# Two-pass fused graph layer and GRU kernel: ordering of the double-buffered feature splits in the second pass

A Trainium2 kernel in raw Bass, reviewed for correctness before it was run.

## The reference

~~~python
import numpy as np
import jax
import jax.numpy as jnp
def _softmax(x, axis=-1):
    return jax.nn.softmax(x, axis=axis)
def _gelu(x):
    return jax.nn.gelu(x, approximate=True)
def _silu(x):
    return jax.nn.silu(x)
def _sigmoid(x):
    return jax.nn.sigmoid(x)
def _layernorm(x, axis=-1, eps=1e-05):
    m = jnp.mean(x, axis=axis, keepdims=True)
    v = jnp.var(x, axis=axis, keepdims=True)
    return (x - m) / jnp.sqrt(v + eps)
def _scatter_add(tgt, idx, src, axis=0):
    return tgt.at[idx].add(src)
def _segment_sum(src, seg, n):
    return jax.ops.segment_sum(src, seg, n)
kernel_name = 'mk_adj_resnorm_d2_adj_r2_b7542e'
def setup_inputs(seed: int=0):
    np.random.seed(seed)
    _w = jnp.asarray
    def _rec_inputs():
        import jax
        import jax.numpy as jnp
        _gk = jax.random.key(seed)
        x = -0.000929 + 1 * jax.random.normal(jax.random.fold_in(_gk, 1), (8192, 128), jnp.float32)
        _w = (1.0 + jnp.arange(8192, dtype=jnp.float32)) ** (-0.5)
        _w = _w / _w.mean()
        _pij = jnp.clip(0.000488281 * _w[:, None] * _w[None, :], 0.0, 1.0)
        _a = jax.random.uniform(jax.random.fold_in(_gk, 2), (8192, 8192)) < _pij
        _a = jnp.logical_or(_a, jnp.eye(8192, dtype=bool))
        _af = _a.astype(jnp.float32)
        _af = _af * jax.random.uniform(jax.random.fold_in(_gk, 3), (8192, 8192), jnp.float32, 0.05, 1)
        adj = _af
        return (x, adj)
    x, adj = _rec_inputs()
    def _L0_gnn_setup():
        import jax, jax.numpy as jnp
        import numpy as np
        EPS = 1e-06
        key = jax.random.key(seed)
        k1, k2, k3 = jax.random.split(key, 3)
        N, F_IN, F_OUT = (4096, 128, 128)
        x = jax.random.normal(k1, (N, F_IN), dtype=jnp.float32)
        adj = jax.random.uniform(k2, (N, N), dtype=jnp.float32)
        stdv = 1.0 / np.sqrt(F_OUT)
        weight = jax.random.uniform(k3, (F_IN, F_OUT), dtype=jnp.float32, minval=-stdv, maxval=stdv)
        return {'x': x, 'adj': adj, 'weight': weight}
    _L0_gnn_all = _L0_gnn_setup()
    _L0_gnn_in = {k: v for k, v in _L0_gnn_all.items() if k in ('weight',)}
    del _L0_gnn_all
    def _L1_gnn_setup():
        import jax, jax.numpy as jnp
        import numpy as np
        N, DIM = (8192, 128)
        def _gru_cell(x, h, W_ih, W_hh, b_ih, b_hh):
            gi = x @ W_ih.T + b_ih
            gh = h @ W_hh.T + b_hh
            i_r, i_z, i_n = jnp.split(gi, 3, axis=-1)
            h_r, h_z, h_n = jnp.split(gh, 3, axis=-1)
            r = jax.nn.sigmoid(i_r + h_r)
            z = jax.nn.sigmoid(i_z + h_z)
            n = jnp.tanh(i_n + r * h_n)
            return (1.0 - z) * n + z * h
        key = jax.random.key(seed)
        ks = jax.random.split(key, 8)
        states = jax.random.normal(ks[0], (N, DIM), dtype=jnp.float32)
        adj = jax.random.uniform(ks[1], (N, N), dtype=jnp.float32)
        s = 1.0 / np.sqrt(DIM)
        W_msg = jax.random.uniform(ks[2], (DIM, DIM), minval=-s, maxval=s, dtype=jnp.float32)
        b_msg = jax.random.uniform(ks[3], (DIM,), minval=-s, maxval=s, dtype=jnp.float32)
        W_ih = jax.random.uniform(ks[4], (3 * DIM, DIM), minval=-s, maxval=s, dtype=jnp.float32)
        W_hh = jax.random.uniform(ks[5], (3 * DIM, DIM), minval=-s, maxval=s, dtype=jnp.float32)
        b_ih = jax.random.uniform(ks[6], (3 * DIM,), minval=-s, maxval=s, dtype=jnp.float32)
        b_hh = jax.random.uniform(ks[7], (3 * DIM,), minval=-s, maxval=s, dtype=jnp.float32)
        return {'states': states, 'adj': adj, 'W_msg': W_msg, 'b_msg': b_msg, 'W_ih': W_ih, 'W_hh': W_hh, 'b_ih': b_ih, 'b_hh': b_hh}
    _L1_gnn_all = _L1_gnn_setup()
    _L1_gnn_in = {k: v for k, v in _L1_gnn_all.items() if k in ('W_msg', 'b_msg', 'W_ih', 'W_hh', 'b_ih', 'b_hh')}
    del _L1_gnn_all
    return {'x': x, 'adj': adj, 'L0_gnn_weight': _L0_gnn_in['weight'], 'L1_gnn_W_msg': _L1_gnn_in['W_msg'], 'L1_gnn_b_msg': _L1_gnn_in['b_msg'], 'L1_gnn_W_ih': _L1_gnn_in['W_ih'], 'L1_gnn_W_hh': _L1_gnn_in['W_hh'], 'L1_gnn_b_ih': _L1_gnn_in['b_ih'], 'L1_gnn_b_hh': _L1_gnn_in['b_hh']}
def reference(x, adj, L0_gnn_weight, L1_gnn_W_msg, L1_gnn_b_msg, L1_gnn_W_ih, L1_gnn_W_hh, L1_gnn_b_ih, L1_gnn_b_hh):
    import jax
    import jax.numpy as jnp
    def _L0_gnn_ref(x, adj, weight):
        import jax, jax.numpy as jnp
        import numpy as np
        EPS = 1e-06
        N = adj.shape[0]
        a_tilde = adj + jnp.eye(N, dtype=adj.dtype)
        d_inv_sqrt = jax.lax.rsqrt(jnp.sum(adj, axis=1) + EPS)
        adj_norm = d_inv_sqrt[:, None] * a_tilde * d_inv_sqrt[None, :]
        support = x @ weight
        return adj_norm @ support
    def _L1_gnn_ref(states, adj, W_msg, b_msg, W_ih, W_hh, b_ih, b_hh):
        import jax, jax.numpy as jnp
        import numpy as np
        N, DIM = (8192, 128)
        def _gru_cell(x, h, W_ih, W_hh, b_ih, b_hh):
            gi = x @ W_ih.T + b_ih
            gh = h @ W_hh.T + b_hh
            i_r, i_z, i_n = jnp.split(gi, 3, axis=-1)
            h_r, h_z, h_n = jnp.split(gh, 3, axis=-1)
            r = jax.nn.sigmoid(i_r + h_r)
            z = jax.nn.sigmoid(i_z + h_z)
            n = jnp.tanh(i_n + r * h_n)
            return (1.0 - z) * n + z * h
        agg = adj @ states
        msg = jax.nn.relu(agg @ W_msg.T + b_msg)
        return _gru_cell(msg, states, W_ih, W_hh, b_ih, b_hh)
    x = _layernorm(x + _L0_gnn_ref(x, adj, L0_gnn_weight), axis=-1)
    x = _layernorm(x + _L1_gnn_ref(x, adj, L1_gnn_W_msg, L1_gnn_b_msg, L1_gnn_W_ih, L1_gnn_W_hh, L1_gnn_b_ih, L1_gnn_b_hh), axis=-1)
    return x
_drawn_inputs = setup_inputs
def setup_inputs(seed=0):
    import zlib
    import numpy as np
    out = dict(_drawn_inputs(seed))
    spreads = {}
    factors = {'L1_gnn_b_msg': 8.0, 'L1_gnn_b_ih': 3.22, 'L1_gnn_b_hh': 5.087}
    for name, (base, spread) in spreads.items():
        noise = np.random.default_rng([zlib.crc32(name.encode()), seed]).standard_normal(out[name].shape)
        drawn = base * np.exp(spread * noise) if base else spread * noise
        out[name] = jnp.asarray(drawn.astype(out[name].dtype))
    for name, factor in factors.items():
        out[name] = (out[name] * factor).astype(out[name].dtype)
    return out
~~~

## The kernel before

This version failed with a data race:

~~~text
RaceCondition: Single-core race (core 0)
WRITE(f0) without proper synchronization with prior op READ(f0) which is PE instruction #894, but this WRITE is only synchronized with PE instructions through #892.
Prior Instruction I-2903 :  PE Matmult out=[dt.float32@bank0_set:[[512, 128], [1, 512]]] in=[dt.float32r@lo_set:[[8192, 128], [1, 512]], dt.float32r@f0_set:[[2048, 128], [1, 128]]] start_tensor_calc=False stop_tensor_calc=False tile_size=(128, 128) tile_position=(0, 0) 
Current Instruction I-8380 : ACT Activation out=[dt.float32r@f0_set:[[2048, 128], [256, 4], [1, 128]]] in=[dt.float32@feat0_set+7168:[[8192, 128], [1, 512]], 0, 1, 0] func=ActivationFunctionType.Copy  update:S[hi_ready]++1
~~~

~~~python
import concourse.bass as bass
from concourse import mybir
from contextlib import ExitStack
def gnn_resnorm_kernel(nc, adj_blocks, x_t, x, w0, wmsg_t, b_msg, wih_t, whh_t, b_ih, b_hh, out):
    f32, f32r = mybir.dt.float32, mybir.dt.float32r
    ALU, ACT = mybir.AluOpType, mybir.ActivationFunctionType
    D = 128
    N = x.shape[0]
    W = 512
    NT = N // W
    KC = W // 128
    LN_EPS, DEG_EPS = 1e-5, 1e-6
    def depth(k):
        return min(k, 2 if k <= 9 else 1)
    def kept_tile(i, k):
        return i <= k <= i + 2 and k - i <= depth(k)
    def early(i, k):
        return k < i or kept_tile(i, k)
    RING1 = [0, 1, 2, 3, 10, 11, 12]
    KEEP = [4, 5, 6, 7, 8, 9]
    def panel_order(P):
        low = list(range(P))
        far = [k for k in range(P + 1, NT) if not kept_tile(P, k)]
        kept = [k for k in range(P, NT) if kept_tile(P, k)]
        head, tail = low[:max(0, P - 2)], low[max(0, P - 2):]
        mixed = sorted([((j + 0.5) / len(head), 0, k) for j, k in enumerate(head)] +
                       [((j + 0.5) / len(far), 1, k) for j, k in enumerate(far)])
        body = [k for _, _, k in mixed]
        cut = max(0, min(len(body), 11 - len(kept)))
        return body[:cut] + kept + body[cut:] + tail
    T1 = [(P, k) for P in range(NT) for k in panel_order(P)]
    at1 = {t: n for n, t in enumerate(T1)}
    slot_of1, before1, loads1 = [], [], []
    held = {}
    count = {s: 0 for s in RING1 + KEEP}
    ring_n = 0
    for n, (P, k) in enumerate(T1):
        if kept_tile(P, k):
            s = min((s for s in KEEP if s not in held or T1[held[s]][1] < P),
                    key=lambda s: held.get(s, -1))
        else:
            s = RING1[ring_n % len(RING1)]
            ring_n += 1
        slot_of1.append(s)
        before1.append(held.get(s))
        count[s] += 1
        loads1.append(count[s])
        held[s] = n
    lower_at, burst_rows = {}, {}
    products = []
    for P in range(NT):
        products += [(P, k) for k in range(P)]
        burst_rows[P] = [i for i in range(P + 1) if kept_tile(i, P)]
        products += [(i, P) for i in burst_rows[P]]
    product_no = {t: n + 1 for n, t in enumerate(products)}
    first_product = {i: min((t for t in products if t[0] == i), key=lambda t: product_no[t]) for i in range(NT)}
    final_product = {i: max((t for t in products if t[0] == i), key=lambda t: product_no[t]) for i in range(NT)}
    evict_order = sorted(range(NT), key=lambda i: (final_product[i][1] if final_product[i][1] >= i else i, -i))
    evict_no = {i: n + 1 for n, i in enumerate(evict_order)}
    NACC = 4
    whole = [i for i in range(NT) if all(early(i, k) for k in range(NT))]
    rows2 = [i for i in range(NT - 1, -1, -1) if i not in whole]
    rows3 = [15, 0, 14, 1, 13, 2, 12, 3, 11, 4, 10, 5, 9, 6, 8, 7]
    T2 = [(i, k) for i in rows2 for k in range(NT - 1, -1, -1) if not early(i, k)]
    N2 = len(T2)
    end2 = {i: max(n for n, t in enumerate(T2) if t[0] == i) for i in rows2}
    start2 = {i: min(n for n, t in enumerate(T2) if t[0] == i) for i in rows2}
    T2 += [(i, k) for i in rows3 for k in range(NT - 1, -1, -1) if early(i, k)]
    NN = len(T2)
    end3 = {i: max(n for n in range(N2, NN) if T2[n][0] == i) for i in rows3}
    start3 = {i: min(n for n in range(N2, NN) if T2[n][0] == i) for i in rows3}
    gru_at, g = {}, -100
    for i in rows3:
        g = max(end3[i], g + 9)
        gru_at[i] = g
    TAIL = 18
    norm_rows = whole[::-1] + rows2
    norm_no = {i: q for q, i in enumerate(norm_rows)}
    gru_no = {i: q for q, i in enumerate(rows3)}
    def normed_row(n, d):
        return next((i for i in rows2 if end2[i] + d == n), None)
    def gru_row(n, d):
        return next((i for i in rows3 if gru_at[i] + d == n), None)
    RING2, RING3 = [0, 1, 2, 3], [0, 1, 2, 3, 13, 14]
    slot_of2, before2, loads2 = [], [], []
    held2, count2 = {}, {s: count.get(s, 0) for s in RING3}
    for n in range(NN):
        if n < N2:
            s = RING2[n % 4]
        else:
            first = (N2 % 4)
            order = [(first + j) % 4 for j in range(4)] + [13, 14]
            s = order[(n - N2) % 6]
        slot_of2.append(s)
        before2.append(held2.get(s))
        count2[s] += 1
        loads2.append(count2[s])
        held2[s] = n
    NHI = 3
    x_rows = x.rearrange("(t p) f -> p t f", p=128)
    out_rows = out.rearrange("(t p) f -> p t f", p=128)
    ctx = ExitStack()
    with ctx:
        def sb(name, shape, dt=f32, at=ctx):
            return at.enter_context(nc.sbuf_tensor(name, shape, dt))
        def sem(name):
            return ctx.enter_context(nc.semaphore(name))
        part = sb("part", [128, N])
        with ExitStack() as s:
            kept = sb("kept", [128, 8, KC, W], at=s)
        x1s = sb("x1s", [128, N // 128, 2, D], f32r)
        with ExitStack() as s:
            colsum = sb("colsum", [128, 2, KC, W], at=s)
            spare = sb("spare", [128, 1, KC, W], at=s)
        hi = sb("hi", [128, NHI, KC, W], f32r)
        with ExitStack() as s:
            feat0 = sb("feat0", [128, N // 128, D], at=s)
        tall = sb("tall", [128, W])
        xin = sb("xin", [128, 2, KC, D])
        with ExitStack() as s:
            more = sb("more", [128, 2, KC, W], at=s)
        more_lo = sb("more_lo", [128, 2, KC, W], f32r)
        x1t = sb("x1t", [128, 2, W])
        msgt = sb("msgt", [128, W])
        gr = sb("gr", [128, W])
        gz = sb("gz", [128, W])
        with ExitStack() as s:
            ring = sb("ring", [128, 4, KC, W], at=s)
        lo = sb("lo", [128, 4, KC, W], f32r)
        with ExitStack() as s:
            csum = sb("csum", [128, 2, W], at=s)
            xt = sb("xt", [128, 2, W], at=s)
        with ExitStack() as s:
            f0 = sb("f0", [128, 2, KC, 2, D], f32r, at=s)
        gn = sb("gn", [128, W])
        newt = sb("newt", [128, W])
        sb("gap", [128, 2, W])
        y = sb("y", [128, 2, KC, D])
        stats = sb("stats", [128, 2, KC, 6])
        mv = sb("mv", [128, 2, KC, 2])
        var = sb("var", [128, 2, KC, 1])
        rstd = sb("rstd", [128, 2, KC, 1])
        dege = sb("dege", [128, KC])
        dinv = sb("dinv", [128, N // 128])
        mhalf = sb("mhalf", [128, KC])
        eps_ln = sb("eps_ln", [128, KC, 1])
        ones = sb("ones", [128, 1])
        ident = sb("ident", [128, 128])
        identr = sb("identr", [128, 128], f32r)
        w0_s = sb("w0_s", [128, D])
        wmsg_s = sb("wmsg_s", [128, D])
        wih_s = sb("wih_s", [128, 3 * D])
        whh_s = sb("whh_s", [128, 3 * D])
        bmsg_s = sb("bmsg_s", [128, 1])
        bih_s = sb("bih_s", [128, 3])
        bhh_s = sb("bhh_s", [128, 3])
        brz = sb("brz", [128, 2])
        weights = [(w0_s[:, :], w0), (wmsg_s[:, :], wmsg_t), (wih_s[:, :], wih_t), (whh_s[:, :], whh_t),
                   (bmsg_s[:, :], b_msg), (bih_s[:, :], b_ih), (bhh_s[:, :], b_hh)]
        NW = len(weights)
        bank = [ctx.enter_context(nc.psum_tensor(f"bank{i}", [128, W], f32)) for i in range(8)]
        p_supp, p_deg = bank[6], bank[7]
        acc0, acc1, tr = (bank[0], bank[7]), (bank[6], bank[1]), (bank[4], bank[5])
        p_x, p_rows, p_r, p_z, p_in, p_hn = bank[4], bank[5], bank[0], bank[7], bank[2], bank[3]
        def raw(s):
            if s < 4:
                return ring[:, s]
            if s < 12:
                return kept[:, s - 4]
            return spare[:, 0] if s == 12 else more[:, s - 13]
        def low(n):
            s = slot_of2[n]
            return lo[:, s] if s < 4 else more_lo[:, s - 13]
        slot_in = [sem(f"slot_in{s}") for s in range(15)]
        xt_in = [sem(f"xt_in{s}") for s in range(2)]
        xin_in = [sem(f"xin_in{s}") for s in range(2)]
        stored = [sem(f"stored{s}") for s in range(2)]
        weights_in = sem("weights_in")
        consts, zeroed = sem("consts"), sem("zeroed")
        sum_done, csum_ready, deg_done, deg_ready, dinv_ready = (
            sem("sum_done"), sem("csum_ready"), sem("deg_done"), sem("deg_ready"), sem("dinv_ready"))
        supp_done, feat0_ready, prod_done, evicted = (
            sem("supp_done"), sem("feat0_ready"), sem("prod_done"), sem("evicted"))
        hi_ready, lo_ready, tile_done = sem("hi_ready"), sem("lo_ready"), sem("tile_done")
        first_done, tall_ready, turned = sem("first_done"), sem("tall_ready"), sem("turned")
        y_ready, stats_ready, var_ready, veps_ready, rstd_ready = (
            sem("y_ready"), sem("stats_ready"), sem("var_ready"), sem("veps_ready"), sem("rstd_ready"))
        x1_ready, x1_hi_ready, x1_whole, spilled = (
            sem("x1_ready"), sem("x1_hi_ready"), sem("x1_whole"), sem("spilled"))
        agg_ready, x1t_done, x1t_ready = sem("agg_ready"), sem("x1t_done"), sem("x1t_ready")
        msg_done, msg_ready, gates_done, rz_ready = (
            sem("msg_done"), sem("msg_ready"), sem("gates_done"), sem("rz_ready"))
        nmul_done, npre_ready, n_ready = sem("nmul_done"), sem("npre_ready"), sem("n_ready")
        diff_done, new_ready, rows_done = sem("diff_done"), sem("new_ready"), sem("rows_done")
        out_ready = sem("out_ready")
        block = ctx.enter_context(nc.Block())
        @block.sync
        def _(sp):
            def load(s, i, k):
                P, Q, rows = i // 2, k // 2, (i % 2) * W
                for h in range(2):
                    src = adj_blocks[P * 8 + (P - Q) % 8, 2 * (k % 2) + h, :, :, rows:rows + W]
                    sp.dma_start(raw(s)[:, 2 * h:2 * h + 2, :], src).then_inc(slot_in[s], 16)
            def load_xt(P):
                if P >= 2:
                    sp.wait_ge(supp_done, P - 1)
                sp.dma_start(xt[:, P % 2, :], x_t[:, P * W:(P + 1) * W]).then_inc(xt_in[P % 2], 16)
            def slot_free1(m):
                sp.wait_ge(sum_done, m + 1)
                if early(*T1[m]):
                    sp.wait_ge(prod_done, product_no[T1[m]])
            for n, (P, k) in enumerate(T1):
                if before1[n] is not None:
                    slot_free1(before1[n])
                s = slot_of1[n]
                load(s, P, k)
                if n % NT == 1 and P == 0:
                    load_xt(0)
                if n % NT == 9 and P + 1 < NT:
                    load_xt(P + 1)
            for n, (i, k) in enumerate(T2):
                s = slot_of2[n]
                if before2[n] is not None:
                    sp.wait_ge(tile_done, before2[n] + 1)
                elif s in held:
                    slot_free1(held[s])
                else:
                    sp.wait_ge(lo_ready, N2)
                load(s, i, k)
        @block.tensor
        def _(pe):
            def support(P):
                pe.wait_ge(xt_in[P % 2], (P // 2) * 16 + 16)
                if P:
                    pe.wait_ge(feat0_ready, P)
                for c in range(KC):
                    mm = pe.matmul(p_supp[:, c * D:(c + 1) * D], xt[:, P % 2, c * 128:(c + 1) * 128], w0_s[:, :],
                                   start=True, stop=True)
                mm.then_inc(supp_done, 1)
            def degrees(P):
                pe.wait_ge(csum_ready, P + 1)
                if P:
                    pe.wait_ge(deg_ready, P)
                for b in range(KC):
                    for j in range(2):
                        mm = pe.matmul(p_deg[:, b:b + 1], csum[:, j, b * 128:(b + 1) * 128], ones[:, :],
                                       start=j == 0, stop=j == 1)
                mm.then_inc(deg_done, 1)
            def product(i, k):
                n = at1[(i, k)]
                first = first_product[i] == (i, k)
                if first and i >= NACC:
                    pe.wait_ge(evicted, evict_no[i - NACC])
                pe.wait_ge(slot_in[slot_of1[n]], loads1[n] * 32)
                tile = raw(slot_of1[n])
                for c in range(KC):
                    mm = pe.matmul(bank[i % NACC][:, :], feat0[:, k * KC + c, :], tile[:, c, :],
                                   start=first and c == 0, stop=final_product[i] == (i, k) and c == KC - 1,
                                   skip_group_check=True)
                mm.then_inc(prod_done, 1)
            def burst(P):
                pe.wait_ge(feat0_ready, P + 1)
                if first_product[P] != (P, P):
                    add_self(P)
                for i in burst_rows[P]:
                    product(i, P)
                if first_product[P] == (P, P):
                    add_self(P)
            def add_self(P):
                for c in range(KC):
                    pe.matmul(bank[P % NACC][:, c * 128:(c + 1) * 128], feat0[:, P * KC + c, :], ident[:, :],
                              start=False, stop=False, skip_group_check=True)
            pe.wait_ge(consts, 2)
            pe.wait_ge(zeroed, 4)
            pe.wait_ge(weights_in, NW * 16)
            support(0)
            for P in range(NT):
                for k in range(max(0, P - 2)):
                    product(P, k)
                degrees(P)
                for k in range(max(0, P - 2), P):
                    product(P, k)
                burst(P)
                if P + 1 < NT:
                    support(P + 1)
            def layer(n, stationary, acc, start, stop):
                for c in range(KC):
                    fh, fl = stationary(c)
                    ah, al = hi[:, n % NHI, c, :], low(n)[:, c, :]
                    pe.matmul(acc[:, :], fh, ah, start=start and c == 0, stop=False, skip_group_check=True)
                    pe.matmul(acc[:, :], fh, al, start=False, stop=False, skip_group_check=True)
                    mm = pe.matmul(acc[:, :], fl, ah, start=False, stop=stop and c == KC - 1, skip_group_check=True)
                return mm
            def layer0(n):
                i, k = T2[n]
                j = rows2.index(i)
                pe.wait_ge(lo_ready, n + 1)
                if n == start2[i] and j == 1:
                    pe.wait_ge(deg_ready, NT)
                if n == start2[i] and j >= 2:
                    pe.wait_ge(tall_ready, j - 1)
                mm = layer(n, lambda c: (f0[:, n % 2, c, 0, :], f0[:, n % 2, c, 1, :]), acc0[j % 2],
                           n == start2[i], n == end2[i])
                if n == end2[i]:
                    mm.then_inc(first_done, 1)
            def layer1(n):
                i, k = T2[n]
                if n >= N2:
                    j = len(rows2) + rows3.index(i)
                    begin, stop = n == start3[i], n == end3[i]
                    pe.wait_ge(lo_ready, n + 1)
                else:
                    j = rows2.index(i)
                    begin, stop = n == start2[i], n == end2[i]
                if begin and j == 1:
                    pe.wait_ge(evicted, NT)
                if begin and 2 <= j < len(rows2) + 2:
                    pe.wait_ge(spilled, j - 1)
                if begin and j >= len(rows2) + 2:
                    pe.wait_ge(agg_ready, j - len(rows2) - 1)
                pe.wait_ge(x1_whole, norm_no[k] + 1)
                layer(n, lambda c: (x1s[:, k * KC + c, 0, :], x1s[:, k * KC + c, 1, :]), acc1[j % 2],
                      begin, stop).then_inc(tile_done, 1)
            def turn(i):
                q = norm_no[i]
                if i in whole:
                    pe.wait_ge(evicted, evict_no[i])
                else:
                    pe.wait_ge(tall_ready, rows2.index(i) + 1)
                if q >= 2:
                    pe.wait_ge(y_ready, q - 1)
                for c in range(KC):
                    of = part[:, i * W + c * 128:i * W + (c + 1) * 128] if i in whole else tall[:, c * 128:(c + 1) * 128]
                    mm = pe.transpose(tr[q % 2][:, c * D:(c + 1) * D], of, ident[:, :])
                mm.then_inc(turned, 1)
            def x1t_step(i):
                g = gru_no[i]
                if g == 0:
                    pe.wait_ge(y_ready, NT)
                else:
                    pe.wait_ge(msg_ready, g)
                for c in range(KC):
                    pe.matmul(p_x[:, c * 128:(c + 1) * 128], x1s[:, i * KC + c, 0, :], identr[:, :], start=True, stop=False,
                              skip_group_check=True)
                    mm = pe.matmul(p_x[:, c * 128:(c + 1) * 128], x1s[:, i * KC + c, 1, :], identr[:, :], start=False,
                                   stop=True, skip_group_check=True)
                mm.then_inc(x1t_done, 1)
            def msg_step(i):
                g = gru_no[i]
                pe.wait_ge(agg_ready, g + 1)
                pe.wait_ge(x1t_ready, g + 1)
                pe.matmul(p_x[:, :], wmsg_s[:, :], tall[:, :], start=True, stop=True).then_inc(msg_done, 1)
                h = x1t[:, g % 2, :]
                if g:
                    pe.wait_ge(npre_ready, g)
                pe.matmul(p_r[:, :], whh_s[:, 0:D], h, start=True, stop=False)
                pe.matmul(p_z[:, :], whh_s[:, D:2 * D], h, start=True, stop=False)
                pe.matmul(p_hn[:, :], whh_s[:, 2 * D:3 * D], h, start=True, stop=True)
            def gates_step(i):
                g = gru_no[i]
                pe.wait_ge(msg_ready, g + 1)
                pe.matmul(p_r[:, :], wih_s[:, 0:D], msgt[:, :], start=False, stop=True)
                pe.matmul(p_z[:, :], wih_s[:, D:2 * D], msgt[:, :], start=False, stop=True)
                pe.matmul(p_in[:, :], wih_s[:, 2 * D:3 * D], msgt[:, :], start=True, stop=True).then_inc(gates_done, 1)
            def rows_step(i):
                g = gru_no[i]
                pe.wait_ge(new_ready, g + 1)
                if g:
                    pe.wait_ge(out_ready, g)
                for c in range(KC):
                    mm = pe.transpose(p_rows[:, c * D:(c + 1) * D], newt[:, c * 128:(c + 1) * 128], ident[:, :])
                mm.then_inc(rows_done, 1)
            layer0(0)
            for i in whole[::-1][:2]:
                turn(i)
            layer0(1)
            layer1(0)
            for i in whole[::-1][2:]:
                turn(i)
            for n in range(1, NN + TAIL):
                if 2 <= n < N2:
                    layer0(n)
                i = normed_row(n, 1)
                if i is not None:
                    turn(i)
                if n < NN:
                    layer1(n)
                i = gru_row(n, 1)
                if i is not None:
                    x1t_step(i)
                i = gru_row(n, 3)
                if i is not None:
                    msg_step(i)
                i = gru_row(n, 5)
                if i is not None:
                    gates_step(i)
                i = gru_row(n, 11)
                if i is not None:
                    rows_step(i)
        @block.scalar
        def _(act):
            for dst, src in weights:
                act.dma_start(dst, src).then_inc(weights_in, 16)
            def feature(P):
                act.wait_ge(deg_done, P + 1)
                act.activation(dege[:, :], p_deg[:, 0:KC], ACT.Copy, bias=DEG_EPS).then_inc(deg_ready, 1)
                act.wait_ge(supp_done, P + 1)
                act.wait_ge(dinv_ready, P + 1)
                for c in range(KC):
                    ins = act.activation(feat0[:, P * KC + c, :], p_supp[:, c * D:(c + 1) * D], ACT.Copy,
                                         scale=dinv[:, P * KC + c:P * KC + c + 1])
                ins.then_inc(feat0_ready, 1)
            def evict(i):
                act.wait_ge(prod_done, product_no[final_product[i]])
                act.activation(part[:, i * W:(i + 1) * W], bank[i % NACC][:, :], ACT.Copy).then_inc(evicted, 1)
            def split_hi(n):
                i, k = T2[n]
                act.wait_ge(slot_in[slot_of2[n]], loads2[n] * 32)
                if n < 2:
                    act.wait_ge(csum_ready, 15 + n)
                elif n == 2:
                    act.wait_ge(prod_done, product_no[T1[held[12]]] if early(*T1[held[12]]) else 1)
                else:
                    act.wait_ge(tile_done, n - NHI + 1)
                ins = act.activation(hi[:, n % NHI], raw(slot_of2[n]), ACT.Copy)
                if n < N2:
                    if n == 0:
                        act.wait_ge(feat0_ready, NT)
                    ins = act.activation(f0[:, n % 2, :, 0, :], feat0[:, k * KC:(k + 1) * KC, :], ACT.Copy)
                ins.then_inc(hi_ready, 1)
            def x1_hi(i):
                q = norm_no[i]
                act.wait_ge(x1_ready, q + 1)
                act.activation(x1s[:, i * KC:(i + 1) * KC, 0, :], y[:, q % 2], ACT.Copy).then_inc(x1_hi_ready, 1)
            def spill(i):
                j = rows2.index(i)
                act.wait_ge(tile_done, end2[i] + 1)
                act.wait_ge(tall_ready, j + 1)
                act.activation(part[:, i * W:(i + 1) * W], acc1[j % 2][:, :], ACT.Copy).then_inc(spilled, 1)
            def x1t_step(i):
                g = gru_no[i]
                act.wait_ge(x1t_done, g + 1)
                if g >= 2:
                    act.wait_ge(new_ready, g - 1)
                act.activation(x1t[:, g % 2, :], p_x[:, :], ACT.Copy).then_inc(x1t_ready, 1)
            def msg_step(i):
                act.wait_ge(msg_done, gru_no[i] + 1)
                act.activation(msgt[:, :], p_x[:, :], ACT.Relu, bias=bmsg_s[:, 0:1]).then_inc(msg_ready, 1)
            def rz_step(i):
                act.wait_ge(gates_done, gru_no[i] + 1)
                act.activation(gr[:, :], p_r[:, :], ACT.Sigmoid, bias=brz[:, 0:1])
                act.activation(gz[:, :], p_z[:, :], ACT.Sigmoid, bias=brz[:, 1:2], scale=-1.0).then_inc(rz_ready, 1)
            def n_step(i):
                act.wait_ge(npre_ready, gru_no[i] + 1)
                act.activation(gn[:, :], gn[:, :], ACT.Tanh, bias=bih_s[:, 2:3]).then_inc(n_ready, 1)
            for P in range(NT):
                feature(P)
                if P < NT - 1:
                    for i in evict_order:
                        if max(final_product[i][1], i) == P:
                            evict(i)
            split_hi(0)
            split_hi(1)
            for i in evict_order:
                if max(final_product[i][1], i) == NT - 1:
                    evict(i)
            split_hi(2)
            for i in whole[::-1]:
                x1_hi(i)
            for n in range(3, NN + TAIL):
                if n < NN:
                    split_hi(n)
                i = normed_row(n, 3)
                if i is not None:
                    spill(i)
                i = normed_row(n, 5)
                if i is not None:
                    x1_hi(i)
                i = gru_row(n, 5)
                if i is not None:
                    x1t_step(i)
                i = gru_row(n, 6)
                if i is not None:
                    msg_step(i)
                i = gru_row(n, 9)
                if i is not None:
                    rz_step(i)
                i = gru_row(n, 11)
                if i is not None:
                    n_step(i)
        @block.vector
        def _(dve):
            dve.memset(ones[:, :], 1.0).then_inc(zeroed, 1)
            dve.memset(mhalf[:, :], -0.5).then_inc(zeroed, 1)
            dve.memset(eps_ln[:, :, :], LN_EPS).then_inc(zeroed, 1)
            dve.wait_ge(consts, 2)
            dve.tensor_copy(identr[:, :], ident[:, :])
            dve.wait_ge(weights_in, NW * 16)
            dve.tensor_tensor(brz[:, 0:1], bih_s[:, 0:1], bhh_s[:, 0:1], ALU.add)
            dve.scalar_tensor_tensor(brz[:, 1:2], bih_s[:, 1:2], -1.0, bhh_s[:, 1:2], ALU.mult, ALU.subtract)\
               .then_inc(zeroed, 1)
            def flat(tile):
                return tile.rearrange("p c r -> p (c r)")
            for P in range(NT):
                cs = flat(colsum[:, P % 2])
                for t in range(1, NT):
                    n = P * NT + t
                    if t == 1:
                        dve.wait_ge(slot_in[slot_of1[n - 1]], loads1[n - 1] * 32)
                        if P >= 2:
                            dve.wait_ge(csum_ready, P - 1)
                        a = flat(raw(slot_of1[n - 1]))
                    else:
                        dve.wait_ge(sum_done, n)
                        a = cs
                    dve.wait_ge(slot_in[slot_of1[n]], loads1[n] * 32)
                    dve.tensor_tensor(cs, a, flat(raw(slot_of1[n])), ALU.add).then_inc(sum_done, 2 if t == 1 else 1)
                dve.wait_ge(sum_done, (P + 1) * NT)
                if P:
                    dve.wait_ge(deg_done, P)
                dve.tensor_tensor(csum[:, :, :], colsum[:, P % 2, 0:2, :], colsum[:, P % 2, 2:4, :], ALU.add)\
                   .then_inc(csum_ready, 1)
            def split_lo(n):
                i, k = T2[n]
                dve.wait_ge(hi_ready, n + 1)
                ins = dve.tensor_tensor(flat(low(n)), flat(raw(slot_of2[n])), flat(hi[:, n % NHI]).bitcast(f32),
                                        ALU.subtract)
                if n < N2:
                    ins = dve.tensor_tensor(f0[:, n % 2, :, 1, :], feat0[:, k * KC:(k + 1) * KC, :],
                                            f0[:, n % 2, :, 0, :].bitcast(f32), ALU.subtract)
                ins.then_inc(lo_ready, 1)
            def norm_stats(at, src):
                for c in range(KC):
                    ins = dve.bn_stats(stats[:, at % 2, c, :], src(c))
                ins.then_inc(stats_ready, 1)
                dve.wait_ge(stats_ready, at + 1)
                for c in range(KC):
                    ins = dve.bn_aggr(mv[:, at % 2, c, :], stats[:, at % 2, c, :])
                ins.then_inc(var_ready, 1)
            def normalize(at, src, dst):
                dve.wait_ge(rstd_ready, at + 1)
                for c in range(KC):
                    ins = dve.tensor_scalar(dst(c), src(c), mv[:, at % 2, c, 0:1], rstd[:, at % 2, c, :],
                                            ALU.subtract, ALU.mult)
                return ins
            def tall_step(i):
                j = rows2.index(i)
                dve.wait_ge(first_done, j + 1)
                if norm_no[i] > len(whole):
                    dve.wait_ge(turned, norm_no[i])
                dve.tensor_tensor(tall[:, :], part[:, i * W:(i + 1) * W], acc0[j % 2][:, :], ALU.add)\
                   .then_inc(tall_ready, 1)
            def row_step(i):
                q = norm_no[i]
                dve.wait_ge(turned, q + 1)
                dve.wait_ge(xin_in[q % 2], (q // 2) * 16 + 16)
                for c in range(KC):
                    ins = dve.scalar_tensor_tensor(y[:, q % 2, c, :], tr[q % 2][:, c * D:(c + 1) * D],
                                                   dinv[:, i * KC + c:i * KC + c + 1], xin[:, q % 2, c, :],
                                                   ALU.mult, ALU.add)
                ins.then_inc(y_ready, 1)
                dve.wait_ge(y_ready, q + 1)
                norm_stats(q, lambda c: y[:, q % 2, c, :])
            def x1_step(i):
                q = norm_no[i]
                normalize(q, lambda c: y[:, q % 2, c, :], lambda c: y[:, q % 2, c, :]).then_inc(x1_ready, 1)
            def x1_lo(i):
                q = norm_no[i]
                dve.wait_ge(x1_hi_ready, q + 1)
                dve.tensor_tensor(x1s[:, i * KC:(i + 1) * KC, 1, :], y[:, q % 2],
                                  x1s[:, i * KC:(i + 1) * KC, 0, :].bitcast(f32), ALU.subtract).then_inc(x1_whole, 1)
            def agg_step(i):
                g = gru_no[i]
                acc = acc1[(len(rows2) + g) % 2]
                dve.wait_ge(tile_done, end3[i] + 1)
                if g:
                    dve.wait_ge(msg_done, g)
                if i in whole:
                    ins = dve.tensor_copy(tall[:, :], acc[:, :])
                else:
                    dve.wait_ge(spilled, rows2.index(i) + 1)
                    ins = dve.tensor_tensor(tall[:, :], part[:, i * W:(i + 1) * W], acc[:, :], ALU.add)
                ins.then_inc(agg_ready, 1)
            def npre_step(i):
                g = gru_no[i]
                dve.wait_ge(rz_ready, g + 1)
                if g:
                    dve.wait_ge(diff_done, 2 * g)
                dve.scalar_tensor_tensor(gn[:, :], p_hn[:, :], bhh_s[:, 2:3], gr[:, :], ALU.add, ALU.mult)\
                   .then_inc(nmul_done, 1)
                dve.wait_ge(nmul_done, g + 1)
                dve.tensor_tensor(gn[:, :], gn[:, :], p_in[:, :], ALU.add).then_inc(npre_ready, 1)
            def new_step(i):
                g = gru_no[i]
                h = x1t[:, g % 2, :]
                dve.wait_ge(n_ready, g + 1)
                if g:
                    dve.wait_ge(rows_done, g)
                dve.tensor_tensor(newt[:, :], h, gn[:, :], ALU.subtract).then_inc(diff_done, 1)
                dve.wait_ge(diff_done, 2 * g + 1)
                dve.tensor_tensor(newt[:, :], newt[:, :], gz[:, :], ALU.mult).then_inc(diff_done, 1)
                dve.wait_ge(diff_done, 2 * g + 2)
                dve.scalar_tensor_tensor(newt[:, :], h, 2.0, newt[:, :], ALU.mult, ALU.subtract).then_inc(new_ready, 1)
            def out_stats(i):
                g = gru_no[i]
                dve.wait_ge(rows_done, g + 1)
                norm_stats(NT + g, lambda c: p_rows[:, c * D:(c + 1) * D])
            def out_step(i):
                g = gru_no[i]
                if g >= 2:
                    dve.wait_ge(stored[g % 2], (g // 2) * 16)
                normalize(NT + g, lambda c: p_rows[:, c * D:(c + 1) * D], lambda c: y[:, g % 2, c, :])\
                    .then_inc(out_ready, 1)
            first = whole[::-1]
            split_lo(0)
            split_lo(1)
            row_step(first[0])
            if len(first) > 1:
                row_step(first[1])
            x1_step(first[0])
            x1_lo(first[0])
            for a, b in zip(first[1:], first[2:]):
                row_step(b)
                x1_step(a)
                x1_lo(a)
            if len(first) > 1:
                x1_step(first[-1])
                x1_lo(first[-1])
            for n in range(2, NN + TAIL):
                if n < NN:
                    split_lo(n)
                i = normed_row(n, 2)
                if i is not None:
                    tall_step(i)
                i = normed_row(n, 3)
                if i is not None:
                    row_step(i)
                i = normed_row(n, 4)
                if i is not None:
                    x1_step(i)
                i = normed_row(n, 5)
                if i is not None:
                    x1_lo(i)
                i = gru_row(n, 3)
                if i is not None:
                    agg_step(i)
                i = gru_row(n, 9)
                if i is not None:
                    npre_step(i)
                i = gru_row(n, 11)
                if i is not None:
                    new_step(i)
                i = gru_row(n, 14)
                if i is not None:
                    out_stats(i)
                i = gru_row(n, 16)
                if i is not None:
                    out_step(i)
        @block.gpsimd
        def _(pool):
            pool.memset(ident[:, :], 0.0).then_inc(consts, 1)
            pool.wait_ge(consts, 1)
            pool.affine_select(out=ident[:, :], in_=ident[:, :], compare_op=ALU.not_equal, fill=1.0,
                               base=0, pattern=[[-1, 128]], channel_multiplier=1).then_inc(consts, 1)
            pool.wait_ge(zeroed, 4)
            for P in range(NT):
                pool.wait_ge(deg_ready, P + 1)
                pool.tensor_tensor(dinv[:, P * KC:(P + 1) * KC], dege[:, :], mhalf[:, :], ALU.pow)\
                    .then_inc(dinv_ready, 1)
            def load_rows(q):
                i = norm_rows[q]
                if q < 2:
                    pool.wait_ge(prod_done, product_no[(NT - 1, 2)])
                else:
                    pool.wait_ge(y_ready, q - 1)
                pool.dma_start(xin[:, q % 2], x_rows[:, i * KC:(i + 1) * KC, :]).then_inc(xin_in[q % 2], 16)
            def deviation(at):
                pool.wait_ge(var_ready, at + 1)
                pool.tensor_tensor(var[:, at % 2], mv[:, at % 2, :, 1:2], eps_ln[:, :, :], ALU.add).then_inc(veps_ready, 1)
                pool.wait_ge(veps_ready, at + 1)
                pool.tensor_tensor(rstd[:, at % 2], var[:, at % 2], mhalf[:, :].rearrange("p (c o) -> p c o", o=1), ALU.pow)\
                    .then_inc(rstd_ready, 1)
            load_rows(0)
            load_rows(1)
            for q in range(NT):
                deviation(q)
                if q + 2 < NT:
                    load_rows(q + 2)
            for g, i in enumerate(rows3):
                deviation(NT + g)
                pool.wait_ge(out_ready, g + 1)
                pool.dma_start(out_rows[:, i * KC:(i + 1) * KC, :], y[:, g % 2]).then_inc(stored[g % 2], 16)
            for s in range(2):
                pool.wait_ge(stored[s], NT // 2 * 16)
def kernel(x, adj, L0_gnn_weight, L1_gnn_W_msg, L1_gnn_b_msg, L1_gnn_W_ih, L1_gnn_W_hh, L1_gnn_b_ih, L1_gnn_b_hh):
    import numpy as np
    import concourse.bacc as bacc
    from concourse.bass_utils import run_bass_kernel_spmd
    W, NP, D = 1024, 8, 128
    a = np.asarray(adj).reshape(NP, W, NP, 4, 2, 128).transpose(0, 2, 3, 5, 4, 1)
    blocks = np.empty((NP * NP, 4, 128, 2, W), a.dtype)
    for P in range(NP):
        for k in range(NP):
            blocks[P * NP + k] = a[P, (P - k) % NP]
    c = np.ascontiguousarray
    arrays = {
        "adj_blocks": blocks,
        "x_t": c(np.asarray(x).T),
        "x": c(np.asarray(x)),
        "w0": c(np.asarray(L0_gnn_weight)),
        "wmsg_t": c(np.asarray(L1_gnn_W_msg).T),
        "b_msg": c(np.asarray(L1_gnn_b_msg).reshape(1, D).T),
        "wih_t": c(np.asarray(L1_gnn_W_ih).T),
        "whh_t": c(np.asarray(L1_gnn_W_hh).T),
        "b_ih": c(np.asarray(L1_gnn_b_ih).reshape(3, D).T),
        "b_hh": c(np.asarray(L1_gnn_b_hh).reshape(3, D).T),
    }
    nc = bacc.Bacc("TRN2", target_bir_lowering=False, num_devices=1)
    aps = {n: nc.dram_tensor(n, v.shape, mybir.dt.from_np(v.dtype), kind="ExternalInput").ap()
           for n, v in arrays.items()}
    out = nc.dram_tensor("out", (NP * W, D), mybir.dt.float32, kind="ExternalOutput").ap()
    gnn_resnorm_kernel(nc, **aps, out=out)
    return run_bass_kernel_spmd(nc, [arrays], core_ids=[0]).results[0]["out"]
~~~

## The change

The kernel computes a normalised graph convolution and a message-passing GRU, each followed by a residual layer norm. It streams the adjacency twice and reuses SBUF heavily between phases. In the second pass, ScalarE and VectorE split each feature block into high and low f32r parts in the two-slot buffer `f0`, which TensorE uses as stationary operands. The change makes `first_done` count every layer-0 tile, so ScalarE can wait for tile n-2 before refilling its `f0` slot. The wait in `tall_step` is renumbered to the new count.

~~~diff
--- before.py
+++ after.py
@@ -298,12 +298,10 @@
                 if n == start2[i] and j == 1:
                     pe.wait_ge(deg_ready, NT)
                 if n == start2[i] and j >= 2:
                     pe.wait_ge(tall_ready, j - 1)
-                mm = layer(n, lambda c: (f0[:, n % 2, c, 0, :], f0[:, n % 2, c, 1, :]), acc0[j % 2],
-                           n == start2[i], n == end2[i])
-                if n == end2[i]:
-                    mm.then_inc(first_done, 1)
+                layer(n, lambda c: (f0[:, n % 2, c, 0, :], f0[:, n % 2, c, 1, :]), acc0[j % 2],
+                      n == start2[i], n == end2[i]).then_inc(first_done, 1)
             def layer1(n):
                 i, k = T2[n]
                 if n >= N2:
                     j = len(rows2) + rows3.index(i)
@@ -425,8 +423,10 @@
                 ins = act.activation(hi[:, n % NHI], raw(slot_of2[n]), ACT.Copy)
                 if n < N2:
                     if n == 0:
                         act.wait_ge(feat0_ready, NT)
+                    if n >= 2:
+                        act.wait_ge(first_done, n - 1)
                     ins = act.activation(f0[:, n % 2, :, 0, :], feat0[:, k * KC:(k + 1) * KC, :], ACT.Copy)
                 ins.then_inc(hi_ready, 1)
             def x1_hi(i):
                 q = norm_no[i]
@@ -544,9 +544,9 @@
                                             ALU.subtract, ALU.mult)
                 return ins
             def tall_step(i):
                 j = rows2.index(i)
-                dve.wait_ge(first_done, j + 1)
+                dve.wait_ge(first_done, end2[i] + 1)
                 if norm_no[i] > len(whole):
                     dve.wait_ge(turned, norm_no[i])
                 dve.tensor_tensor(tall[:, :], part[:, i * W:(i + 1) * W], acc0[j % 2][:, :], ALU.add)\
                    .then_inc(tall_ready, 1)
~~~

## The check

The check is the build for the chip, then a run in the instruction-level simulator with its race detector on. The run must end, and the outputs must be finite and agree with the reference within bounds. The ways it can end:

A. it passes
B. a data race: two accesses to the same memory (SBUF, PSUM or DRAM) that nothing orders, a PSUM bank conflict among them
C. a semaphore race: a wait that different increments can meet, or an increment or clear that is not ordered with a wait and can change what the wait sees
D. deadlock or hang: instructions wait on each other for ever, whether the build finds the cycle, the simulator stops, or the run times out
E. NaN or inf turns up in an output or on the way
F. wrong values: finite, but they differ from the reference by more than the check allows
G. a read of memory that was never written or still holds another tile's data, or an access out of bounds
H. the build refuses the kernel: no space, an operand or instruction that the hardware rules do not allow, or a check of the builder such as low-precision accumulation
I. the chip stops the program with an error

## The review, before the run

**`f0` reuse, the reported race.**
- `layer0` now ends with `.then_inc(first_done, 1)` on its last matmul, for every n. PE issues layer0 in order 0..96, so value n-1 means layer0(n-2) is complete, and that was the last reader of slot n%2.
- ScalarE waits `first_done >= n - 1` before writing the high half. VectorE writes the low half only after `hi_ready >= n + 1`, so it inherits the order.
- VectorE's own read of the old high half precedes `lo_ready`, then layer0(n-2), then `first_done`.

**Counts.** Row lengths in `rows2` (13 down to 0) are 1,2,3,4,5,6,6,7,8,9,10,11,12,13, so N2 = 97 and NN = 256. `first_done` reaches 97. `tall_step` waits for `end2[i] + 1`, at most 97. No other wait uses `first_done`.

**New deadlock?**
- split_hi(2) needs only layer0(0), which needs split_lo(0).
- split_hi(n) needs layer0(n-2), which, from n = 4 on, PE issues after layer1(n-3) and any turn of iteration n-3.
- That turn needs `tall_step` in DVE iteration n-2, hence split_hi(n-2), which is already issued.
- layer1(n-3) needs `x1_whole` for its k, whose x1_hi sits in ACT iteration end2[k]+5. The tightest cases are k=13 (used at 5, end2=0) and k=12 (used at 9, end2=2). Both need an ACT iteration below n.
- `spilled` for row j-2 comes at ACT iteration start2[j]+2-len(j-1), before the iteration that waits. No cycle.

**Aliases.**
- `hi` over `colsum` and `spare`: ordered by `csum_ready` 15/16 and the `prod_done` wait. Later reuse waits `tile_done >= n-2`, i.e. layer1(n-3).
- `feat0` lies under `tall` (k=0), `xin` (1–2), `more` (3–10), `x1t` (11–12), `msgt`, `gr`, `gz` (13–15). Pass 2 reads only k>=3 while `tall` and `xin` are live. `more` waits `lo_ready >= N2`. `x1t` and the gates come after `y_ready >= NT`.
- `x1s` over `kept`: the first write follows a turn, which follows all pass-1 products and sums.
- `gn` and `newt` over `f0`: written after `rz_ready`, which follows every layer0.
- `lo` in place over `ring`: a reload waits for `tile_done` of the slot's previous tile.

**PSUM.**
- bank0 and bank7 (`acc0`): guarded by the earlier eviction of row 12, `deg_ready`, then `tall_ready`. GRU reuse as `p_r`/`p_z` follows `agg_ready`, then `npre_ready`.
- bank6 and bank1 (`acc1`): guarded by `evicted`, `spilled`, then `agg_ready`.
- bank4 and bank5: `y_ready`, then `msg_ready` and `x1t_ready` for `p_x`, and `out_ready` for `p_rows`.
- bank2 and bank3: evicted before use, then `npre_ready`.

**GRU buffers.** gru_at is 112, 121, 131, 140 … 245, 255, with gaps of at least 9. The least direct order is `gz`: rz_step(g) has no direct wait on new_step(g-1). But agg_step(g) runs at DVE iteration gru_at[g]+3 >= gru_at[g-1]+12, after new_step(g-1) at +11. The chain `agg_ready` → msg_step → `gates_done` → rz_step therefore covers it. This is the place that deserves the least trust, because it rests on the 9-tile spacing. `gr`, `gn`, `newt`, `x1t` and `msgt` have explicit or shorter chains. TAIL=18 covers offset 16 from 255.

**`y`, `mv`, `rstd`.** For q >= 2 the slot's previous x1_lo or normalize always precedes the tall_step of the same row as row_step(q) in DVE order (row 11 at 7 against row 13's x1_lo at 5), and row_step(q) waits for `turned`, whose turn waits for that `tall_ready`. Output stores are guarded by `stored`.

**Semaphores.** Each slot's two DMAs are waited on as a full 32, and the next load is gated behind the consumer.

**Numerics and initialisation.** The tile index maps to column k*512+c*128+p. The self term is added once per row. Pass 2 uses hi·hi + hi·lo + lo·hi. `2h-(h-n)(1-z)` is the residual plus GRU. All operands are written before use, and degrees and variances are positive before `pow`. The earlier version already built and simulated into pass 2, and the change adds no new kind of operand.

The remaining risk is that everything after tile 2 of pass 2 had not been exercised.

A 0.80, B 0.08, C 0.01, D 0.04, E 0.01, F 0.04, G 0.01, H 0.005, I 0.005

Forecast: A.

## The result

The version passed the check.

## Why

**The reported race.** The earlier run's message gives operands that can be counted out.

- The write lands in `f0` slot 0 and reads `feat0_set+7168`. 7168 / 128 = 56 = 14·KC, so k = 14.
- The earlier read has `lo` slot 0, `bank0` and the slot-0 high half. `T2` starts (13,15), (12,15), (12,14), so this is `layer0(0)` and the write is `split_hi(2)`.
- At n = 2 the old ScalarE code waited on `slot_in` and `prod_done`. The load behind `slot_in` and the products behind `prod_done` depend on pass-1 work alone, so neither covers `layer0(0)`.
- From n = 3 the wait was `act.wait_ge(tile_done, n - NHI + 1)`, which covers `layer1(n-3)`. That suits the three slots of `hi`, but `f0` has two and needs tile n-2. By code order n = 3 happened to be covered, because PE issues `layer0(1)` before `layer1(0)`. n = 4 was not.

**What orders it now.** Every `layer0` ends in `.then_inc(first_done, 1)`, and ScalarE waits `act.wait_ge(first_done, n - 1)`.

- PE issues tiles 0..96 in order. The Trainium skill's page "TensorE: Matmul & The Clock Gate" says matmuls complete in program order, so one increment on the last matmul covers the tile.
- VectorE's read of the old high half precedes `lo_ready`, hence `layer0(n-2)`, hence `first_done`. Its write of the low half follows `hi_ready`.
- A slip to `n - 2` would cover only tile n-3 and leave the race. A slip to `n + 1` would hang. `split_hi(n)` would wait for `layer0(n)`, which waits on `lo_ready`, which needs the `hi_ready` that `split_hi(n)` raises. Neither was run.

**The renumbered wait.** `dve.wait_ge(first_done, end2[i] + 1)` had to change with the count. With the old `j + 1` the wait would cover only tiles 0 to j. Every row but row 0 would still be ordered by another path: `split_lo(e+2)`, which precedes `tall_step` on VectorE for a row ending at tile e, needs `split_hi(e+2)`, which now waits for `layer0(e)`. Row 0 (j = 13, ending at tile 96) has no such path, since `split_hi(98)` carries no `first_done` wait, so bank7 could be read before `layer0(96)` finished. Not run.

**No new cycle.** For a row ending at tile e, other than row 0 (no split after tile 96 carries the new wait):

- PE places `turn` in iteration e+1, after `layer0(e+1)`.
- VectorE places `tall_step` in iteration e+2, after `split_lo(e+2)`.
- ScalarE's `split_hi(e+2)` now waits for `layer0(e)`, which stands before that `turn` on PE. Each wait points backwards.

In the prologue, `split_hi(2)` stands before the `x1_hi` calls that `layer1(0)` needs. It waits for `layer0(0)`, which PE issues before `layer1(0)`.

**`gz`.** `rz_step(g)` has no direct wait on the last reader, `new_step(g-1)`. Two chains cover it.

- `agg_step(g)` follows `new_step(g-1)` on VectorE, since rows are at least 9 tiles apart.
- `rows_step(g-1)` waits `new_ready` at offset 11 and precedes `gates_step(g)` on PE, at offset 14 or more. `gates_done` then releases `rz_step(g)`.

**Not settled.** The passing run does not show how close the values came to the bound, nor what the extra wait costs in time. It does not isolate any one wait, because no run with a single wait left out is shown apart from the earlier version.

## On a chip

No chip run is shown. The rounding of the f32r copies and products on silicon, and the run time with the added wait, rest on nothing shown. The Trainium skill's page "PSUM — Partial Sum Buffer" says a bank collision on the chip ends with an error status, so the bank hand-overs rely on the same semaphores there.

## The review in hindsight

The forecast was right. Two steps decided it. One was the count that `first_done` at n-1 means `layer0(n-2)` is complete, with VectorE's read drawn in through `lo_ready`. The other was the deadlock trace: "That turn needs `tall_step` in DVE iteration n-2, hence split_hi(n-2), which is already issued." The review also checked the renumbered `tall_step` wait against the new total of 97.

There is one real flaw. The review called `gz` the least trusted place "because it rests on the 9-tile spacing". The `agg_step` chain does need 9: at a spacing of 8, `agg_step(g)` would come before `new_step(g-1)` in the same VectorE iteration. But the chain from `new_ready` through `rows_step(g-1)` and `gates_step(g)` to `gates_done` holds down to a spacing of 7, so the order is sturdier than stated.

A smaller gap is that the review's list for bank6 and bank1 does not name what frees bank6 for `layer1(0)`. It is `feat0_ready`, which `burst` waits on for the last panel.

## What to carry to other kernels

When one wait guards several buffers, compare it with the slot count of each. Here waits sized for three slots of `hi` left two-slot `f0` one tile short, and the race detector caught it at tile 2. When a semaphore changes from one increment per row to one per tile, renumber every wait on it. Then check that the new wait points at work its producer can finish without anything the waiting engine does after that wait.
